# A change to a kernel

A Trainium2 kernel in raw Bass. Each change is traced through the code before it is run; then its result is given, and at the end why.

## The inputs

The reference program's inputs, by name, type and shape:

~~~text
x: float32 [4, 256, 256]
ctx_512: float32 [4, 256, 64]
g_xattn: float32 [2]
g_ffn: float32 [2]
L0_xattn_W_k: float32 [64, 64]
L0_xattn_b_k: float32 [64]
L0_xattn_ln_gamma: float32 [256]
L0_xattn_ln_beta: float32 [256]
L0_ffn_router_w: float32 [8, 256]
L0_ffn_gate_w: float32 [8, 688, 256]
L0_ffn_up_w: float32 [8, 688, 256]
L0_ffn_down_w: float32 [8, 256, 688]
L1_xattn_W: float32 [1, 128]
L1_xattn_b: float32 [1]
L1_ffn_gate_w: float32 [15, 256]
L1_ffn_w1: float32 [15, 176, 256]
L1_ffn_w2: float32 [15, 256, 176]
L1_ffn_w3: float32 [15, 176, 256]
L1_ffn_sw1: float32 [176, 256]
L1_ffn_sw2: float32 [256, 176]
L1_ffn_sw3: float32 [176, 256]
~~~

## The kernel

This version passes the check below. Parts that the changes do not touch are left out, as marked.

~~~python
import concourse.bass as bass
from concourse import mybir
from contextlib import ExitStack
P = 128
B, N, H, D = 4, 256, 256, 64
T = B * N
NT = T // P
NS = NT // 2
AT_ONCE = 4
KH = H // P
HALF = P // 2
E0, F0 = 8, 688
E1, F1 = 15, 176
def most_halves(experts):
    return min(experts * (T // HALF), (2 * T + (HALF - 1) * experts) // HALF)
def most_tiles(experts):
# ... lines 17 to 22 stand in the diff
CH0 = F0 // 2
GU0, GU1 = KH * 2 * F0, KH * 2 * F1
WD0, WD1 = NF0 * H, NF1 * H
GUALL = E0 * GU0
WDALL = E0 * WD0
def second_weights():
    had_gu = had_dn = 0
    for k in range(1, E0):
        gu, dn = min(E1 + 1, k * GU0 // GU1), min(E1 + 1, k * WD0 // WD1)
        if gu > had_gu or dn > had_dn:
            yield k, had_gu, gu, had_dn, dn
        had_gu, had_dn = gu, dn
C_ID = 0
C_LT = C_ID + P
C_SLOT = C_LT + E1 * E1
C_NH = C_SLOT + 2 * S1
# ... lines 39 to 45 stand in the diff
M_WK = M_CTX + T
M_WJ = M_WK + P
M_WI = M_WJ + P
# ... lines 49 to 54 left out
SIM_SCALE = float(N) ** -0.5
NEVER = -3.0e38
UNITS = 4096.0
def build(nc, x, xt, small, vecs, router, const_f, const_h, gu0, wd0, gu1, wd1, out):
    fp32, fp16, i32, u32 = mybir.dt.float32, mybir.dt.float16, mybir.dt.int32, mybir.dt.uint32
    ALU = mybir.AluOpType
    ACT = mybir.ActivationFunctionType
# ... lines 62 to 68 stand in the diff
    x_t = x.rearrange("(i p) h -> p i h", p=P)
    xt_t = xt.rearrange("p (b n) -> p b n", b=B)
    out_t = out.rearrange("(i p) h -> p i h", p=P)
    ctx = ExitStack()
    with ctx:
        def sb(name, shape, dt=fp32):
            return ctx.enter_context(nc.sbuf_tensor(name, shape, dt))
        def sem(name):
            return ctx.enter_context(nc.semaphore(name))
        wgu = sb("wgu", [P, GUALL])
        wdn = sb("wdn", [P, WDALL])
        rows3 = sb("rows3", [P, 3 * NT * H])
        xn, edge, xs = (rows3[:, n * NT * H:(n + 1) * NT * H].rearrange("p (i h) -> p i h", h=H) for n in range(3))
        stage_dn0 = rows3[:, NT * H - WD0:NT * H]
        stage_gu0 = rows3[:, NT * H:NT * H + GU0]
# ... lines 84 to 86 left out
        cf = sb("cf", [P, C_ALL])
        ch = sb("ch", [P, H_ALL], fp16)
        neg_mean = sb("neg_mean", [P, B])
        key_sum = sb("key_sum", [P, B])
# ... lines 91 to 94 left out
        edge_c = sb("edge_c", [P, 3])
        tanh_sum, edge_shift, edge_mean = (sb(x, [P, NT]) for x in ("tanh_sum", "edge_shift", "edge_mean"))
        z_scale, z_bias = sb("z_scale", [P, NT]), sb("z_bias", [P, NT])
        lower = sb("lower", [P, 2 * T])
        keys = edge.rearrange("d (b q) n -> d b q n", q=2)
        xT_all = xn.rearrange("p (b k) n -> p b k n", k=KH)
        values = lower[:, 0:T].rearrange("p (i d) -> p i d", d=P)
        kv = sb("kv", [P, NT, D])
        hh1 = kv[:].rearrange("p i d -> p (i d)")[:, 0:2 * NF1 * FC1].rearrange("p (r f) -> p r f", r=2)
# ... lines 104 to 109 stand in the diff
        mv = sb("mv", [P, NT, 2])
        ve = sb("ve", [P, NT])
        rs = sb("rs", [P, NT])
        mx = sb("mx", [P, NT])
        nmx = sb("nmx", [P, NT])
        sm = sb("sm", [P, NT])
        rc = sb("rc", [P, NT])
        cc = sb("cc", [P, NT])
        off = sb("off", [P, NT])
        x_in = sb("x_in", [P, RING, H])
        xT = sb("xT", [P, 2, H])
# ... lines 121 to 124 left out
        y_sb = sb("y_sb", [P, RING, H])
# ... lines 126 to 129 left out
        gu_copy = y_sb[:].rearrange("p r h -> p (r h)")[:, 0:4 * F1].rearrange("p (r f) -> p r f", f=2 * F1)
        free = (E1 + 1) * GU1
        y_got = wgu[:, free:free + 2 * NT * H].rearrange("p (i k h) -> p i k h", k=2, h=H)
        xnT = wgu[:, free + 2 * NT * H:free + 3 * NT * H].rearrange("p (i h) -> p i h", h=H)
        spare = free + 3 * NT * H
        stage_gu1 = wgu[:, spare:spare + 2 * GU1].rearrange("p (r f) -> p r f", f=GU1)
        stage_dn1 = wgu[:, spare + 2 * GU1:spare + 2 * GU1 + 2 * WD1].rearrange("p (r f) -> p r f", f=WD1)
        psum = [ctx.enter_context(nc.psum_tensor(f"bank{i}", [P, 512], fp32)) for i in range(8)]
        ident = cf[:, C_ID:C_ID + P]
        x_here = [sem(f"x_here{i}") for i in range(B)]
        xt_here = [sem(f"xt_here{i}") for i in range(B)]
        small_here, vec_here, router_here = sem("small_here"), sem("vec_here"), sem("router_here")
# ... lines 142 to 148 stand in the diff
        ones_ready, router_mean, router_ready = sem("ones_ready"), sem("router_mean"), sem("router_ready")
        gates_done = sem("gates_done")
# ... lines 151 to 154 left out
        base_stored, y_added = sem("base_stored"), sem("y_added")
        shares_ready, shares_turned, shares_done = (
            sem("shares_ready"), sem("shares_turned"), sem("shares_done"))
        x2_var, x2_rstd = sem("x2_var"), sem("x2_rstd")
# ... lines 159 to 166 stand in the diff
                   "parts": 3 * NT,
                   "L2": NT * E1, "R2": NT * E1, "top": NT * 8, "which": NT * 8}
        STAY = ("c12", "tok", "dst", "owner", "share", "ends")
        def work(name, *shape, dt=fp32):
            if name not in kept:
                most = LARGEST.get(name, S1)
                if name == "scmp":
                    kept[name] = lower[:, 0:most]
                elif name in STAY:
                    kept[name] = sb("route_" + name, [P, most], dt)
                else:
                    flat = lower[:, filled[0]:filled[0] + most]
# ... lines 179 to 189 left out
        class Mixture:
            def __init__(m, n, experts, tiles, chunks, wide, ahead):
                m.n, m.E, m.S, m.ahead = n, experts, tiles, ahead
# ... lines 193 to 198 stand in the diff
                m.xnT_done, m.xnT_copied = sem(f"xnT_done{n}"), sem(f"xnT_copied{n}")
                m.logits_done, m.picked = sem(f"logits_done{n}"), sem(f"picked{n}")
# ... lines 201 to 203 left out
                m.tokens_ready, m.targets_ready = sem(f"tokens_ready{n}"), sem(f"targets_ready{n}")
                m.experts_ready = sem(f"experts_ready{n}")
                m.rows_stored = sem(f"rows_stored{n}")
                m.x_loaded = [sem(f"x_loaded{n}{r}") for r in range(RING)]
# ... lines 208 to 218 stand in the diff
                m.oh, m.w12 = work("oh", 2, NT, W), work("w12", 2, NT, W)
                m.A = work("A", NT + 1, W, dt=fp16)
# ... lines 221 to 225 left out
                m.tok, m.dst, m.pad = work("tok", tiles, dt=i32), work("dst", tiles, dt=i32), work("pad", tiles)
# ... lines 227 to 234 left out
        share = work("share", S0)
        last_tile = work("ends", E0, dt=i32)
        rest, parts = work("rest", 2 * NT), work("parts", 3, 2 * NT, dt=fp16)
        split = rows3[:].bitcast(fp16)[:, 0:2 * NT * 3 * S0].rearrange(
            "p (i q s) -> p i q s", q=3, s=S0)
        turned = psum[7][:, 0:3 * S0]
        norms_ready, x4_made, x4_squared, z_terms = (
            sem("norms_ready"), sem("x4_made"), sem("x4_squared"), sem("z_terms"))
        mix = [Mixture(0, E0, S0, NF0, FC0, 1), Mixture(1, E1, S1, NF1, FC1, 2)]
# ... lines 244 to 259 left out
        def _(sp):
            for b in range(B):
                sp.dma_start(xT_all[:, b].rearrange("p k n -> p (k n)"), xt_t[:, b]).then_inc(xt_here[b], 16)
                sp.dma_start(xs[:, 2 * b:2 * b + 2, :], x_t[:, 2 * b:2 * b + 2, :]).then_inc(x_here[b], 16)
            sp.dma_start(router_sb[:], router).then_inc(router_here, 16)
            sp.dma_start(ch[:], const_h).then_inc(constb_here, 16)
            def load_expert(n):
                sp.dma_start(wgu[:, n * GU0:(n + 1) * GU0], gu0[n]).then_inc(w0_here[n], 16)
                sp.dma_start(wdn[0:FC0, n * WD0:(n + 1) * WD0], wd0[n]).then_inc(w0_here[n], 16)
            def mark_expert(n):
                sp.wait_ge(w0_here[n], 32)
                sp.nop().then_inc(w0_order, 1)
            for n in range(AT_ONCE):
                load_expert(n)
            for b in range(B):
                sp.wait_ge(x1_made, 2 * b + 2)
                sp.dma_start(sums_t[:, 2 * b:2 * b + 2, :], xs[:, 2 * b:2 * b + 2, :]).then_inc(base_stored, 16)
# ... lines 277 to 282 stand in the diff
            for n in range(AT_ONCE, E0):
                load_expert(n)
            for n in range(AT_ONCE, E0):
                mark_expert(n)
            for m in mix:
                if m is mix[1]:
                    for b in range(B):
                        sp.wait_ge(m.xn_ready, 2 * b + 2)
                        sp.dma_start(rows_t[:, 2 * b:2 * b + 2, :],
                                     xn[:, 2 * b:2 * b + 2, :]).then_inc(m.rows_stored, 16)
                if m is mix[0]:
                    for n, (k, gu_a, gu_z, dn_a, dn_z) in enumerate(second_weights()):
                        if n == 0:
                            sp.wait_ge(ends_ready, 1)
                        end = sp.value_load(last_tile[0:1, k - 1:k], min_val=1, max_val=S0)
                        sp.wait_ge(mix[0].y_done, end)
# ... lines 299 to 313 stand in the diff
                        sp.wait_ge(m.y_stored[r], landed(last, r))
                    for b in range(B):
                        sp.dma_start(y_got[:, 2 * b:2 * b + 2, :, :].rearrange("p i k h -> p i (k h)"),
                                     results_t[:, 2 * b:2 * b + 2, :]).then_inc(m.y_here[b], 16)
            for i in range(NT):
                sp.wait_ge(mix[1].x_new, i + 1)
                sp.dma_start(out_t[:, i, :], xs[:, i, :]).then_inc(out_stored, 16)
            sp.wait_ge(out_stored, 16 * NT)
        @block.gpsimd
        def _(pool):
            minus_half = cf[:, C_NH:C_NH + 1].to_broadcast([P, 2])
# ... lines 325 to 330 left out
            for b in range(1, B):
                rstd(b, s_var, s_rstd, fs)
                rstd(b - 1, mix[0].var, mix[0].rstd)
            rstd(B - 1, mix[0].var, mix[0].rstd)
            def gather(m, t):
                nc.gpsimd.indirect_dma_start(
                    out=x_in[:, t % RING, :], out_offset=None, in_=rows,
                    in_offset=bass.IndirectOffsetOnAxis(ap=m.tok[:, t:t + 1], axis=0)).then_inc(m.x_loaded[t % RING], 16)
            def scatter(m, s):
                if m.n == 0:
                    since(pool, y_added, 16 * s)
                    nc.gpsimd.indirect_dma_start(
                        out=sums, out_offset=bass.IndirectOffsetOnAxis(ap=m.dst[:, s:s + 1], axis=0),
                        in_=y_sb[:, s % RING, :], in_offset=None, compute_op=ALU.add).then_inc(y_added, 16)
                else:
                    nc.gpsimd.indirect_dma_start(
                        out=results, out_offset=bass.IndirectOffsetOnAxis(ap=m.dst[:, s:s + 1], axis=0),
                        in_=y_sb[:, s % RING, :], in_offset=None).then_inc(m.y_stored[s % RING], 16)
            def ready_to_gather(m):
                pool.wait_ge(m.tokens_ready, 1)
                pool.wait_ge(m.rows_stored, 16 * B)
            def exchange(m, begun):
                lead = m.ahead + 1 + RING
                for t in range(begun, lead):
                    since(pool, m.xT_done, t - RING + 1)
# ... lines 356 to 368 stand in the diff
                rstd(b, x2_var, x2_rstd)
            for b in range(B):
# ... lines 371 to 375 left out
        def _(act):
            act.dma_start(small_sb[:], small).then_inc(small_here, 16)
            act.dma_start(cf[:], const_f).then_inc(const_here, 16)
            act.dma_start(vec_sb[:], vecs.to_broadcast([P, V_ALL])).then_inc(vec_here, 16)
# ... lines 380 to 406 left out
            def copy_xnT(m, i, dst):
                act.wait_ge(m.xnT_done, i + 1)
                bank = 5 - i % 2 if m.n == 0 else i % 2
                nc.scalar.activation(dst, psum[bank][:, 0:H], ACT.Copy).then_inc(m.xnT_copied, 1)
            def edge_tanh(h):
                act.wait_ge(sj_done, h + 1)
                for i in range(4 * h, 4 * h + 4):
                    if i == 0:
                        act.wait_ge(si_copied, 1)
                    nc.scalar.activation(edge[:, i, :], psum[h][:, (i // 2 % 2) * N:(i // 2 % 2 + 1) * N],
                                         ACT.Tanh, bias=half_si[:, i:i + 1], scale=0.5,
                                         accum_out=tanh_sum[:, i:i + 1]).then_inc(edge_th, 1)
# ... lines 419 to 456 left out
            act.wait_ge(si_done, 1)
            nc.scalar.activation(half_si[:], psum[5][:, 0:NT], ACT.Copy, scale=0.5).then_inc(si_copied, 1)
            def tanh_half(m, t, r):
                if m.n == 0:
                    for c in range(2):
                        act.wait_ge(m.gu_done, 2 * t + c + 1)
# ... lines 463 to 465 left out
                else:
                    act.wait_ge(m.gu_done, t + 1)
                    since(act, m.h_made, t - 1)
                    late = t - m.S
                    nc.scalar.activation(th[:, r * F1:(r + 1) * F1], psum[r][:, 0:F1], ACT.Tanh,
                                         scale=rs[:, late:late + 1] if late >= NS else 1.0).then_inc(m.th_done, 1)
            def copy_hT(m, s, r):
                act.wait_ge(m.hT_done, s + 1)
                n = min(4, m.chunks) * P
                nc.scalar.activation(hT[0:m.wide, 0:n], psum[4][0:m.wide, 0:n], ACT.Copy,
                                     scale=0.5 / UNITS if m.n == 0 else 2.0).then_inc(m.hT_copied_a, 1)
            def second_owner(m, t):
                return act.value_load(m.owner[0:1, bass.ds(2 * t + 1, 1)], min_val=0, max_val=m.E - 1)
            def stage_down0(t):
                expert = second_owner(mix[0], t)
                weights_of(act, expert, t)
                nc.scalar.activation(stage_dn0[0:FC0, :], wdn[0:FC0, bass.ds(expert * WD0, WD0)],
# ... lines 483 to 489 stand in the diff
            for k in range(KH):
                col = (k * 4 + 2) * CH0
# ... lines 492 to 495 left out
            def step0(s, r):
                copy_hT(m, s, r)
                if s < m.S - 1:
# ... lines 499 to 501 left out
                act.wait_ge(m.y_done, s + 1)
                if s == 0:
                    act.wait_ge(shares_done, 1)
                since(act, y_added, 16 * (s - RING + 1))
                nc.scalar.activation(y_sb[:, r, :], psum[7][:, 0:H], ACT.Copy,
                                     scale=share[:, s:s + 1]).then_inc(m.y_copied, 1)
                if s < m.S - (2 if ONE_LAST else 1):
                    stage_down0(s + 1)
            steps(step0, m.S)
            edge_tanh(1)
            m1 = mix[1]
            def mix_rows(b):
                act.wait_ge(mix_ready, b + 1)
                for i in (2 * b, 2 * b + 1):
                    nc.scalar.activation(xn[:, i, :], xs[:, i, :], ACT.Identity, bias=nmx[:, i:i + 1],
                                         scale=cc[:, i:i + 1]).then_inc(mixed, 1)
# ... lines 518 to 520 left out
            def squares4(b):
                act.wait_ge(x4_made, 2 * b + 2)
# ... lines 523 to 542 left out
            for b in range(B):
                half_norm(b)
            def act_on_shared(i):
                act.wait_ge(m1.gu_done, i + 1)
# ... lines 547 to 552 left out
            def copy_z(i, t):
                act.wait_ge(m1.y_done, t + 1)
                if i == 0:
                    act.wait_ge(z_terms, 1)
                nc.scalar.activation(edge[:, i, :], psum[7][:, 0:H], ACT.Identity, bias=z_bias[:, i:i + 1],
                                     scale=z_scale[:, i:i + 1]).then_inc(z_copied, 1)
            def stage_down1(t):
# ... lines 560 to 567 stand in the diff
                    tanh_half(m1, i + 2, i % 2)
                copy_z(i, i)
                if i == 0:
# ... lines 571 to 575 left out
            def step1(s, r):
# ... lines 577 to 579 left out
                if s < m1.S:
                    act.wait_ge(m1.y_done, s + (NS + 1))
                    if s >= RING:
                        act.wait_ge(m1.y_stored[r], s * 4 - 4 * r)
                    nc.scalar.activation(y_sb[:, r, :], psum[7][:, 0:H], ACT.Copy).then_inc(m1.y_copied, 1)
                    if s < m1.S - 2:
                        stage_down1(s + 2)
                else:
                    copy_z(NS + s - m1.S, NS + s)
            steps(step1, LATE)
        @block.vector
        def _(dve):
            count = [0]
            def then(instruction):
                count[0] += 1
                instruction.then_inc(dve_step, 1)
                dve.wait_ge(dve_step, count[0])
            def did(instruction):
                count[0] += 1
                instruction.then_inc(dve_step, 1)
                return count[0]
            def after(n):
                dve.wait_ge(dve_step, n)
            def stats(src, b, eps, scale, signal):
# ... lines 604 to 609 left out
                nc.vector.tensor_scalar(ve[:, 2 * b:2 * b + 2], mv[:, 2 * b:2 * b + 2, 1], scale, eps,
                                        ALU.mult, ALU.add).then_inc(signal, 1)
            def rows_of_x(i):
                return xs[:, i, :]
            def floors(b):
                dve.wait_ge(x_here[b], 16)
                tiles = (2 * b, 2 * b + 1)
                ends = [did(nc.vector.bn_stats(st[:, i, :], rows_of_x(i))) for i in tiles]
                for i, end in zip(tiles, ends):
                    after(end)
                    last = did(nc.vector.bn_aggr(mv[:, i, :], st[:, i, :]))
                after(last)
                nc.vector.tensor_scalar(floor[:, 2 * b:2 * b + 2], mv[:, 2 * b:2 * b + 2, 1], LN_EPS,
                                        4 * SIM_EPS / SIM_SCALE ** 2, ALU.add, ALU.mult)
            def key_bank(h):
                return psum[3 + 3 * h][:, :].rearrange("d (b n) -> d b n", n=N)
            def key_means(h):
                dve.wait_ge(kvT_done, h + 1)
                then(nc.vector.tensor_reduce(out=key_sum[:, 2 * h:2 * h + 2], in_=key_bank(h), axis=X, op=ALU.add))
                nc.vector.tensor_scalar(neg_mean[:, 2 * h:2 * h + 2], key_sum[:, 2 * h:2 * h + 2], -1.0 / N, None,
                                        ALU.mult).then_inc(means_ready, 1)
            def gamma_keys(b):
                dve.wait_ge(keys_ready, b + 1)
                nc.vector.tensor_tensor(keys[:, b, 1, :], keys[:, b, 0, :], vec_sb[:, V_GAMMA:V_GAMMA + N],
# ... lines 634 to 639 stand in the diff
            dve.wait_ge(vec_here, 16)
            gamma_keys(0)
            floors(1)
# ... lines 643 to 647 left out
            def centre_router():
                dve.wait_ge(router_mean, 1)
                dve.wait_ge(router_here, 16)
                nc.vector.tensor_tensor(router_sb[:], router_sb[:],
                                        psum[7][:, N:N + E0 + E1].unsqueeze(1).to_broadcast([P, KH, E0 + E1]),
                                        ALU.add).then_inc(router_ready, 1)
            def norm_terms(b):
                two = slice(2 * b, 2 * b + 2)
                dve.wait_ge(mix[0].rstd, b + 1)
                nc.vector.scalar_tensor_tensor(out=off[:, two], in0=mv[:, two, 0], scalar=-1.0, in1=rs[:, two],
                                               op0=ALU.mult, op1=ALU.mult).then_inc(norms_ready, 1)
            def score_var(b):
                two = slice(2 * b, 2 * b + 2)
                dve.wait_ge(s_squared, 2 * b + 2)
                nc.vector.scalar_tensor_tensor(out=ve[:, two], in0=squares[:, two], scalar=1.0 / N,
                                               in1=floor[:, two], op0=ALU.mult, op1=ALU.add).then_inc(s_var, 1)
            def score_norm(b):
                tiles = (2 * b, 2 * b + 1)
                dve.wait_ge(s_rstd, b + 1)
                for i in tiles:
                    nc.vector.scalar_tensor_tensor(
                        out=z[:, i % 4, :], in0=psum[SCORES[i % 4]][:, N:2 * N], scalar=fs[:, i:i + 1],
                        in1=vec_sb[:, V_BETA:V_BETA + N], op0=ALU.mult, op1=ALU.add).then_inc(z_made, 1)
# ... lines 671 to 676 left out
            def attend(b):
# ... lines 678 to 682 left out
                for i in (2 * b, 2 * b + 1):
                    nc.vector.scalar_tensor_tensor(
                        out=xs[:, i, :], in0=z[:, i % 4, :], scalar=cc[:, i:i + 1], in1=xs[:, i, :],
                        op0=ALU.mult, op1=ALU.add).then_inc(x1_made, 1)
# ... lines 687 to 695 left out
            nc.vector.tensor_scalar(edge_c[:, 1:2], tg[:, 1:2], 0.4, None, ALU.mult).then_inc(edge_c_ready, 1)
# ... lines 697 to 706 left out
            def route(m):
# ... lines 708 to 712 left out
                def less_best(b):
                    two = slice(2 * b, 2 * b + 2)
# ... lines 715 to 735 left out
                nc.vector.tensor_tensor(m.A[:, 0:NT, :], m.oh[:, 0], m.oh[:, 1], ALU.add).then_inc(m.picked, 1)
# ... lines 737 to 759 left out
                with nc.allow_low_precision("the places are whole numbers below 4096"):
                    then(nc.vector.tensor_reduce(out=m.place, in_=m.w12.rearrange("p k i e -> p (k i) e"),
                                                 axis=X, op=ALU.add))
                then(nc.vector.tensor_scalar(m.hi, m.place, 7, None, ALU.logical_shift_right))
                nc.vector.tensor_scalar(m.lo, m.place, P - 1, None, ALU.bitwise_and)
                then(nc.vector.tensor_tensor(
                    hi1[:, :, 0:m.S], slots[:, 0:m.S].unsqueeze(1).to_broadcast([P, 2 * NT, m.S]),
                    m.hi.unsqueeze(2).to_broadcast([P, 2 * NT, m.S]), ALU.is_equal))
                for i in range(2 * NT):
                    nc.vector.tensor_scalar(lo1[:, i, :], ch[:, H_LO:H_LO + P], m.lo[:, i:i + 1], val32[:, i:i + 1],
                                            ALU.is_equal, ALU.mult).then_inc(m.onehots_ready, 1)
            def tokens(m):
                dve.wait_ge(m.inverse_done, 1)
                then(nc.vector.tensor_scalar(m.dst, m.inverse, -1.0, 0.0, ALU.add, ALU.max))
                nc.vector.tensor_scalar(m.tok, m.dst, 1, None, ALU.logical_shift_right).then_inc(m.tokens_ready, 1)
            def owners(m):
                E = m.E
                then(nc.vector.tensor_tensor(m.incl, m.base, m.tl, ALU.add))
                then(nc.vector.tensor_tensor(
                    m.scmp[0:1], cf[0:1, C_SLOT:C_SLOT + 2 * m.S].unsqueeze(2).to_broadcast([1, 2 * m.S, E - 1]),
                    m.incl[0:1, 0:E - 1].unsqueeze(1).to_broadcast([1, 2 * m.S, E - 1]), ALU.is_ge))
                then(nc.vector.tensor_reduce(out=m.ownf[0:1, :], in_=m.scmp[0:1], axis=X, op=ALU.add))
                nc.vector.tensor_copy(m.owner[0:1, :], m.ownf[0:1, :]).then_inc(m.experts_ready, 1)
            def targets(m):
# ... lines 784 to 790 stand in the diff
                    nc.vector.scalar_tensor_tensor(out=m.dst, in0=m.inverse, scalar=-1.0, in1=m.pad,
                                                   op0=ALU.add, op1=ALU.add).then_inc(m.targets_ready, 1)
            def weights(m):
                dve.wait_ge(m.exps, m.n + 1)
                if m.n == 0:
                    then(nc.vector.tensor_scalar(m.den, m.ed, 1.0, None, ALU.add))
                else:
                    then(nc.vector.tensor_reduce(out=m.den, in_=m.L2, axis=X, op=ALU.add))
                then(nc.vector.reciprocal(m.p1, m.den))
                if m.n == 0:
                    then(nc.vector.tensor_scalar(m.c1, m.p1, tg[:, 2:3], UNITS, ALU.mult, ALU.mult))
                else:
                    then(nc.vector.tensor_scalar(m.c1, m.p1, tg[:, 3:4], None, ALU.mult))
                then(nc.vector.tensor_tensor(m.c2, m.c1, m.ed, ALU.mult))
# ... lines 805 to 809 left out
            def split_shares(m):
                c12 = m.c12.rearrange("p k i -> p (k i)")
                then(nc.vector.tensor_copy(parts[:, 0], c12))
# ... lines 813 to 815 left out
                dve.wait_ge(m.rows_stored, 16 * B)
# ... lines 817 to 821 left out
            def sum_shares():
# ... lines 823 to 825 left out
                nc.vector.tensor_tensor(share, share, mix[0].pad, ALU.mult).then_inc(shares_done, 1)
            def copy_hT(m, s, r):
                dve.wait_ge(m.hT_done, s + 1)
                nc.vector.tensor_scalar(hT[0:m.wide, 4 * P:NF0 * P], psum[5][0:m.wide, 0:(NF0 - 4) * P], 0.5 / UNITS, None,
                                        ALU.mult).then_inc(m.hT_copied_v, 1)
            def hidden(m, t, r, half_step, halves=(0, 1)):
# ... lines 832 to 841 left out
                else:
# ... lines 843 to 845 left out
                    nc.vector.scalar_tensor_tensor(out=hh1[:, r, 0:F1], in0=th[:, cols], scalar=1.0,
                                                   in1=psum[r][:, 0:F1], op0=ALU.add,
# ... lines 848 to 851 left out
            def copy_xT(m, t, r):
                dve.wait_ge(m.xT_done, t + 1)
                nc.vector.tensor_copy(xT[:, r, :], psum[6][:, 0:H]).then_inc(m.xT_copied, 1)
# ... lines 855 to 862 left out
            def stage_gate_up1(t):
                expert = second_owner(mix[1], t)
                nc.vector.tensor_copy(stage_gu1[:, t % 2, :], wgu[:, bass.ds(expert * GU1 + GU1, GU1)]
# ... lines 866 to 872 stand in the diff
            then(nc.vector.tensor_scalar(m.pad, m.inverse, 1.0, None, ALU.max))
            copy_xT(m, 0, 0)
# ... lines 875 to 882 left out
            stage_gate_up0(1, expert, 1)
            then(nc.vector.tensor_scalar(m.incl[0:1], m.incl[0:1], 1.0, None, ALU.add))
# ... lines 885 to 890 stand in the diff
                    copy_xT(m, s + 2, r % 2)
                    expert = second_owner(m, s + 2)
                    weights_of(dve, expert, s + 2)
                if s < m.S - 1:
                    hidden(m, s + 1, r, m.half, (0,))
                if s < m.S - 2:
                    stage_gate_up0(s + 2, expert, 0)
                if s < m.S - 1:
# ... lines 899 to 904 stand in the diff
                ends = [did(nc.vector.scalar_tensor_tensor(
                    out=xs[:, i, :], in0=y_got[:, i, 0, :], scalar=m.c1[:, i:i + 1], in1=xs[:, i, :],
                    op0=ALU.mult, op1=ALU.add)) for i in (2 * b, 2 * b + 1)]
                for i, end in zip((2 * b, 2 * b + 1), ends):
                    after(end)
                    nc.vector.scalar_tensor_tensor(
# ... lines 911 to 953 stand in the diff
                nc.vector.scalar_tensor_tensor(
                    out=m1.L2, in0=m1.L2, scalar=2.0, in1=rs[:].unsqueeze(2).to_broadcast([P, NT, E1]),
                    op0=ALU.mult, op1=ALU.mult).then_inc(m1.shifted, 1)
                nc.vector.tensor_tensor(z_bias[:], mv[:, :, 0], edge_mean[:], ALU.add)
                nc.vector.scalar_tensor_tensor(out=z_scale[:], in0=rs[:], scalar=tg[:, 3:4], in1=rs[:],
                                               op0=ALU.mult, op1=ALU.mult).then_inc(z_terms, 1)
            def hidden_early(i):
# ... lines 961 to 965 left out
                nc.vector.scalar_tensor_tensor(out=hh1[:, i % 2, 0:F1], in0=th_early[:, i, :], scalar=1.0,
                                               in1=gate_up[:, 0:F1], op0=ALU.add, op1=ALU.mult).then_inc(half_shared, 1)
# ... lines 968 to 970 left out
            def add_early(i):
                dve.wait_ge(z_copied, i + 1)
                nc.vector.tensor_tensor(xs[:, i, :], edge[:, i, :], xs[:, i, :], ALU.add).then_inc(z_added, 1)
            route(m1)
            hidden_early(0)
            tokens(m1)
            scale_scores()
# ... lines 978 to 985 stand in the diff
            hidden_early(3)
            stage_gate_up1(1)
# ... lines 988 to 996 left out
            def step1(s, r):
                if s < m1.S - 3:
# ... lines 999 to 1001 left out
                if s < m1.S - 4:
# ... lines 1003 to 1006 left out
            def add_late(i):
                dve.wait_ge(z_copied, i + 1)
                nc.vector.tensor_tensor(xs[:, i, :], edge[:, i, :], xs[:, i, :], ALU.add).then_inc(late_added, 1)
# ... lines 1010 to 1020 left out
        def _(pe):
            mm = nc.tensor.matmul
# ... lines 1023 to 1060 left out
            def turn_x4(i):
                pe.wait_ge(x4_made, i + 1)
# ... lines 1063 to 1098 left out
            def edges(h):
                mm(psum[h][:, :], wj, ctx_all[:, h * 512:(h + 1) * 512], start=True,
                   stop=True).then_inc(sj_done, 1)
# ... lines 1102 to 1115 left out
            pe.wait_ge(oT_copied, B)
# ... lines 1117 to 1130 left out
            last.then_inc(si_done, 1)
# ... lines 1132 to 1139 left out
            def turn_h(m, s, r):
                rows = hh if m.n == 0 else hh1[:, r, :]
                pe.wait_ge(m.h_made, (s + 1) * (2 if m.n == 0 else 1))
                if m.n == 0 and s == 0:
                    pe.wait_ge(si_copied, 1)
                for j in range(m.chunks):
                    bank, col = (4, j * P) if j < 4 else (5, (j - 4) * P)
# ... lines 1147 to 1149 left out
            def down(m, s, first, second):
                pe.wait_ge(m.hT_copied_a, s + 1)
                if m.n == 0:
                    pe.wait_ge(m.hT_copied_v, s + 1)
# ... lines 1154 to 1157 left out
                last.then_inc(m.y_done, 1)
# ... lines 1159 to 1161 left out
            def gate_up0(t, r):
# ... lines 1163 to 1166 left out
                for c in range(2):
# ... lines 1168 to 1177 left out
                    last.then_inc(m.gu_done, 1)
            def down0(s, r):
# ... lines 1180 to 1183 left out
                if ONE_LAST and s == m.S - 1:
                    down(m, s, lambda j: wdn[0:FC0, bass.ds(at + j * H, H)], None)
                else:
                    pe.wait_ge(m.dn_staged, s + 1)
                    down(m, s, lambda j: wdn[0:FC0, bass.ds(at + j * H, H)],
                         lambda j: stage_dn0[0:FC0, j * H:(j + 1) * H])
# ... lines 1190 to 1194 left out
            for i in range(2 * NT):
                last = mm(turned, lo1[:, i, :], split[:, i].rearrange("p q s -> p (q s)"),
                          start=(i == 0), stop=(i == 2 * NT - 1))
            last.then_inc(shares_turned, 1)
            def step0(s, r):
                turn_h(m, s, r)
                if s < m.S - 2:
                    turn_x(m, s + 2, (r + 2) % RING)
                if s < m.S - 1:
                    gate_up0(s + 1, (r + 1) % 2)
# ... lines 1205 to 1212 stand in the diff
                for k in range(KH):
                    for part, w in ((FIRST, first), (SECOND, second)):
                        last = mm(psum[r][part, 0:2 * F1], src[:, k * P:(k + 1) * P][:, part], w(k),
                                  start=(k == 0), stop=(k == KH - 1))
                last.then_inc(m1.gu_done, 1)
# ... lines 1218 to 1221 left out
            def gate_up_slots(t, r):
                at = owner(m1, t) * GU1 + GU1
                pe.wait_ge(m1.xT_copied, t + 1)
# ... lines 1225 to 1231 stand in the diff
                if i + 1 < NT:
# ... lines 1233 to 1240 stand in the diff
                    pe.wait_ge(m1.th_done, i - 1)
                gate_up_shared(i % 2, xnT[:, i, :])
            inverse(m1)
            def down_shared(t):
                def weights(j):
                    return wdn[0:FC1, j * H:(j + 1) * H]
# ... lines 1247 to 1259 left out
            def step1(s, r):
# ... lines 1261 to 1265 left out
                elif s < LATE - 2:
                    gate_up_shared(r % 2, xnT[:, NS + s + 2 - m1.S, :])
                if s == 0:
                    pe.wait_ge(z_copied, NS)
                since(pe, m1.y_copied, min(s, m1.S))
                if s < m1.S:
                    at = owner(m1, s) * WD1 + WD1
                    pe.wait_ge(m1.dn_staged, s + 1)
                    down(m1, s + NS, lambda j: wdn[0:FC1, bass.ds(at + j * H, H)],
                         lambda j: stage_dn1[0:FC1, s % 2, j * H:(j + 1) * H])
                else:
                    pe.wait_ge(z_copied, NS + s - m1.S)
                    down_shared(s + NS)
            steps(step1, LATE)
def _constants():
    import numpy as np
    c = np.zeros((P, C_ALL), np.float32)
    c[:, C_ID:C_ID + P] = np.eye(P)
    c[:, C_LT:C_LT + E1 * E1] = np.tril(np.ones((E1, E1)), -1).ravel()
    c[:, C_SLOT:C_SLOT + 2 * S1] = np.arange(2 * S1)
    c[:, C_NH] = -0.5
    token = P * np.arange(NT)[None, :] + np.arange(P)[:, None]
# ... lines 1288 to 1293 stand in the diff
def kernel(**inputs):
    import numpy as np
# ... lines 1296 to 1301 left out
    small[0:D, M_CTX:M_CTX + T] = a["ctx_512"].reshape(T, D).T
    small[D, M_CTX:M_CTX + T] = 1.0
    for half in (M_WK, M_WK + D):
        small[0:D, half:half + D] = a["L0_xattn_W_k"].T
# ... lines 1306 to 1310 left out
    router = np.concatenate([a["L0_ffn_router_w"], a["L1_ffn_gate_w"]], 0).T.reshape(KH, P, E0 + E1)
    def split(w, halves):
        e, f, _ = w.shape
# ... lines 1314 to 1317 left out
    gu1 = np.stack([split(shared_first(a["L1_ffn_w1"], a["L1_ffn_sw1"]), 1),
# ... lines 1319 to 1341 left out
~~~

## The check

Each version is built for the chip and then run in the instruction-level simulator with its race detector on. The run must end, and the outputs must be finite and agree with the reference within bounds. A version can fail by a data race, a semaphore race, a deadlock, NaN or inf, wrong values, a read of memory that it has not written, or a refusal by the build. The simulator fills memory that was never written with NaN and refuses most reads of bytes that still belong to an earlier tile.

## Change 1, to the kernel above

~~~diff
--- before.py
+++ after.py
@@ -17,6 +17,7 @@
     return -(-most_halves(experts) // 2)
 S0, S1 = most_tiles(E0), most_tiles(E1)
 ONE_LAST = most_halves(E0) < 2 * S0
+ADDED = S0 - 2
 LATE = S1 + NT - NS
 NF0, NF1 = -(-F0 // P), -(-F1 // P)
 FC0, FC1 = 120, 96
@@ -39,7 +40,8 @@
 C_VAL = C_NH + 1
 C_PAD = C_VAL + 2 * NT
 C_JUNK = C_PAD + S1
-C_ALL = C_JUNK + 1
+C_HALF = C_JUNK + 1
+C_ALL = C_HALF + 1
 H_TRI, H_ONE, H_LO, H_ALL = 0, P, 2 * P, 3 * P
 RING = 4
 M_CTX = 0
@@ -62,7 +64,7 @@
     X = mybir.AxisListType.X
     rows = nc.dram_tensor("rows", (T, H), fp32).ap()
     results = nc.dram_tensor("results", (2 * T + S1 * P, H), fp32).ap()
-    sums = nc.dram_tensor("sums", (T + P, H), fp32).ap()
+    sums = nc.dram_tensor("sums", (2 * (T + P), H), fp32).ap()
     sums_t = sums.rearrange("(i p) h -> p i h", p=P)
     rows_t = rows.rearrange("(i p) h -> p i h", p=P)
     results_t = results[0:2 * T, :].rearrange("(i p k) h -> p i (k h)", p=P, k=2)
@@ -104,6 +106,8 @@
         half_si = sb("half_si", [P, NT])
         half_b = sb("half_b", [P, NT])
         pT = sb("pT", [P, 2, H])
+        block_of = sb("block_of", [P, NT])
+        is_here = lower[:, 0:2 * T].rearrange("p (q i n) -> p q i n", q=2, i=NT)
         oT = lower[:, T:2 * T].rearrange("p (i n) -> p i n", n=P)
         z = sb("z", [P, 4, N])
         st = sb("st", [P, NT, 6])
@@ -142,7 +146,8 @@
         const_here, constb_here = sem("const_here"), sem("constb_here")
         w0_here = [sem(f"w0_here{i}") for i in range(E0)]
         w0_order, first_staged, ends_ready = sem("w0_order"), sem("first_staged"), sem("ends_ready")
-        w1_here = [sem(f"w1_here{i}") for i, _ in enumerate(second_weights())]
+        w1_here = sem("w1_here")
+        W1_ALL = 16 * sum((gu_z > gu_a) + (dn_z > dn_a) for _, gu_a, gu_z, dn_a, dn_z in second_weights())
         out_stored = sem("out_stored")
         kvT_done, kv_done, kv_copied = sem("kvT_done"), sem("kv_done"), sem("kv_copied")
         means_ready, keys_ready, gamma_keys_ready = sem("means_ready"), sem("keys_ready"), sem("gamma_keys_ready")
@@ -159,8 +164,9 @@
         mix_ready, mixed = sem("mix_ready"), sem("mixed")
         half_shared, gu_copied, z_copied, z_added, late_added = (
             sem("half_shared"), sem("gu_copied"), sem("z_copied"), sem("z_added"), sem("late_added"))
-        sj_done, si_done, si_copied, edge_th, edge_c_ready, edge_ready = (
-            sem("sj_done"), sem("si_done"), sem("si_copied"), sem("edge_th"), sem("edge_c_ready"), sem("edge_ready"))
+        sj_done, si_done, si_copied, edge_th, edge_c_ready = (
+            sem("sj_done"), sem("si_done"), sem("si_copied"), sem("edge_th"), sem("edge_c_ready"))
+        marked, rest_done, zero_made = sem("marked"), sem("rest_done"), sem("zero_made")
         kept, filled = {}, [0]
         LARGEST = {"oh": 2 * NT * E1, "w12": 2 * NT * E1, "A": (NT + 1) * E1,
                    "lt": E1 * E1, "scmp": 2 * S1 * (E1 - 1), "owner": 2 * S1, "ownf": 2 * S1, "place": 2 * NT, "c12": 2 * NT, "rest": 2 * NT, "share": S0, "lo": 2 * NT, "hi": 2 * NT,
@@ -193,6 +199,8 @@
                 m.chunks, m.wide = chunks, wide
                 m.logits = [psum[bank][:, 0:2 * experts].rearrange("p (i e) -> p i e", e=experts)
                             for bank in ((2, 7, 0, 1) if n == 0 else (4, 5, 3, 6))]
+                if n == 1:
+                    m.late_rows = [psum[bank][:, :].rearrange("p (j h) -> p j h", j=2) for bank in (4, 5, 3, 6)]
                 m.ranks = psum[0 if n == 0 else 2][:, 0:(NT + 1) * experts].rearrange("p (i e) -> p i e", e=experts)
                 m.inverse = psum[3][:, 0:tiles]
                 m.var, m.rstd, m.xn_ready = sem(f"var{n}"), sem(f"rstd{n}"), sem(f"xn_ready{n}")
@@ -208,11 +216,14 @@
                 m.xT_done, m.xT_copied = sem(f"xT_done{n}"), sem(f"xT_copied{n}")
                 m.gu_done, m.th_done, m.h_made = sem(f"gu_done{n}"), sem(f"th_done{n}"), sem(f"h_made{n}")
                 m.hT_done = sem(f"hT_done{n}")
-                m.hT_copied_a, m.hT_copied_v = sem(f"hT_copied_a{n}"), sem(f"hT_copied_v{n}")
+                m.hT_copied_a = sem(f"hT_copied_a{n}")
+                if n == 0:
+                    m.hT_copied_v = sem("hT_copied_v")
                 m.y_done, m.y_copied = sem(f"y_done{n}"), sem(f"y_copied{n}")
                 m.y_stored = [sem(f"y_stored{n}{r}") for r in range(RING if n else 0)]
                 m.y_here = [sem(f"y_here{n}{b}") for b in range(B)]
-                m.x_new = sem(f"x_new{n}")
+                if n == 1:
+                    m.x_new = sem("x_new")
                 m.half = sem(f"half{n}")
                 m.gu_staged, m.dn_staged = sem(f"gu_staged{n}"), sem(f"dn_staged{n}")
                 W, k2 = experts, 2 * NT
@@ -277,6 +288,9 @@
                 sp.wait_ge(mix[0].xn_ready, 2 * b + 2)
                 sp.dma_start(rows_t[:, 2 * b:2 * b + 2, :], xn[:, 2 * b:2 * b + 2, :]).then_inc(mix[0].rows_stored, 16)
             sp.dma_start(sums_t[:, NT, :], xs[:, NT - 1, :]).then_inc(base_stored, 16)
+            sp.wait_ge(zero_made, 1)
+            sp.dma_start(sums_t[:, NT + 1:2 * NT + 2, :],
+                         y_sb[:, 0:1, :].to_broadcast([P, NT + 1, H])).then_inc(base_stored, 16)
             for n in range(AT_ONCE):
                 mark_expert(n)
             sp.wait_ge(mix[0].x_loaded[1], 16)
@@ -299,15 +313,20 @@
                         if gu_z > gu_a:
                             sp.dma_start(
                                 wgu[:, gu_a * GU1:gu_z * GU1].rearrange("p (e n) -> p e n", n=GU1),
-                                gu1[gu_a:gu_z].rearrange("e p n -> p e n")).then_inc(w1_here[n], 16)
+                                gu1[gu_a:gu_z].rearrange("e p n -> p e n")).then_inc(w1_here, 16)
                         if dn_z > dn_a:
                             sp.dma_start(
                                 wdn[0:FC1, dn_a * WD1:dn_z * WD1].rearrange("p (e n) -> p e n", n=WD1),
-                                wd1[dn_a:dn_z].rearrange("e p n -> p e n")).then_inc(w1_here[n], 16)
+                                wd1[dn_a:dn_z].rearrange("e p n -> p e n")).then_inc(w1_here, 16)
                 if m is mix[0]:
-                    sp.wait_ge(y_added, 16 * S0)
+                    sp.wait_ge(y_added, 16 * ADDED)
+                    sp.wait_ge(m.gu_done, 2 * S0)
                     for b in range(B):
                         sp.dma_start(xs[:, 2 * b:2 * b + 2, :], sums_t[:, 2 * b:2 * b + 2, :]).then_inc(m.y_here[b], 16)
+                        if b == 1:
+                            sp.wait_ge(m.y_done, S0 - 1)
+                        sp.dma_start(xn[:, 2 * b:2 * b + 2, :],
+                                     sums_t[:, NT + 1 + 2 * b:NT + 3 + 2 * b, :]).then_inc(m.y_here[b], 16)
                 else:
                     for r in range(RING):
                         last = (m.S - 1 - r) // RING * RING + r
@@ -356,13 +375,14 @@
                     gather(m, t)
                 pool.wait_ge(m.targets_ready, 1)
                 if m.n == 0:
-                    pool.wait_ge(base_stored, 16 * (B + 1))
+                    pool.wait_ge(base_stored, 16 * (B + 2))
                 for s in range(m.S):
                     if s + lead < m.S:
                         pool.wait_ge(m.xT_done, s + lead - RING + 1)
                         gather(m, s + lead)
-                    pool.wait_ge(m.y_copied, s + 1)
-                    scatter(m, s)
+                    if m.n == 1 or s < ADDED:
+                        pool.wait_ge(m.y_copied, s + 1)
+                        scatter(m, s)
             ready_to_gather(mix[0])
             exchange(mix[0], 0)
             for b in range(B):
@@ -483,7 +503,7 @@
                                      ACT.Copy).then_inc(mix[0].dn_staged, 1)
             m = mix[0]
             act.wait_ge(m.experts_ready, 1)
-            act.wait_ge(base_stored, 16 * (B + 1))
+            act.wait_ge(base_stored, 16 * (B + 2))
             act.wait_ge(m.rows_stored, 16 * B)
             expert = second_owner(m, 0)
             weights_of(act, expert, 0)
@@ -560,8 +580,7 @@
                 expert = second_owner(m1, t)
                 nc.scalar.activation(stage_dn1[0:FC1, t % 2, :], wdn[0:FC1, bass.ds(expert * WD1 + WD1, WD1)],
                                      ACT.Copy).then_inc(m1.dn_staged, 1)
-            for n, (_, gu_a, gu_z, dn_a, dn_z) in enumerate(second_weights()):
-                act.wait_ge(w1_here[n], 16 * (gu_z > gu_a) + 16 * (dn_z > dn_a))
+            act.wait_ge(w1_here, W1_ALL)
             for i in range(NS):
                 copy_hT(m1, i, i % 2)
                 if i >= NS - 2:
@@ -634,6 +653,7 @@
                                         ALU.mult).then_inc(gamma_keys_ready, 1)
             nc.vector.memset(filler, -1.0 / H).then_inc(ones_ready, 1)
             nc.vector.memset(hh[:, F0:NF0 * FC0], 0.0)
+            nc.vector.memset(y_sb[:, 0, :], 0.0).then_inc(zero_made, 1)
             floors(0)
             key_means(0)
             key_means(1)
@@ -784,7 +804,8 @@
                 if m.n == 0:
                     then(nc.vector.tensor_scalar(m.pad, m.inverse, 0.0, cf[:, C_JUNK:C_JUNK + 1],
                                                  ALU.is_equal, ALU.mult))
-                    nc.vector.tensor_tensor(m.dst, m.tok, m.pad, ALU.add).then_inc(m.targets_ready, 1)
+                    nc.vector.scalar_tensor_tensor(out=m.dst, in0=m.tok, scalar=cf[:, C_HALF:C_HALF + 1], in1=m.pad,
+                                                   op0=ALU.add, op1=ALU.add).then_inc(m.targets_ready, 1)
                 else:
                     then(nc.vector.scalar_tensor_tensor(out=m.pad, in0=m.inverse, scalar=0.0,
                                                         in1=cf[:, C_PAD:C_PAD + m.S], op0=ALU.is_equal, op1=ALU.mult))
@@ -866,7 +887,7 @@
                                       ).then_inc(mix[1].gu_staged, 1)
             m = mix[0]
             dve.wait_ge(m.experts_ready, 1)
-            dve.wait_ge(base_stored, 16 * (B + 1))
+            dve.wait_ge(base_stored, 16 * (B + 2))
             expert = second_owner(m, 0)
             weights_of(dve, expert, 0)
             stage_gate_up0(0, expert, 0)
@@ -885,6 +906,14 @@
             then(nc.vector.tensor_copy(last_tile[0:1], m.incl[0:1]))
             then(nc.vector.tensor_scalar(last_tile[0:1], last_tile[0:1], 1, None, ALU.logical_shift_right))
             nc.vector.tensor_scalar(last_tile[0:1], last_tile[0:1], 1, None, ALU.max).then_inc(ends_ready, 1)
+            def mark_tokens(q):
+                tile = ADDED + q
+                then(nc.vector.scalar_tensor_tensor(
+                    out=block_of[:], in0=cf[:, C_SLOT:C_SLOT + NT], scalar=-float(P),
+                    in1=m.tok[:, tile:tile + 1].to_broadcast([P, NT]), op0=ALU.mult, op1=ALU.add))
+                nc.vector.tensor_tensor(
+                    is_here[:, q], ch[:, H_LO:H_LO + P].unsqueeze(1).to_broadcast([P, NT, P]),
+                    block_of[:].unsqueeze(2).to_broadcast([P, NT, P]), ALU.is_equal).then_inc(marked, 1)
             def step0(s, r):
                 copy_hT(m, s, r)
                 if s < m.S - 2:
@@ -899,6 +928,8 @@
                     hidden(m, s + 1, r, m.half, (1,))
                 if s < m.S - 2:
                     stage_gate_up0(s + 2, expert, 1)
+                if 2 <= s < 4:
+                    mark_tokens(s - 2)
             steps(step0, m.S)
             def combine(m, b):
                 dve.wait_ge(m.y_here[b], 16)
@@ -911,43 +942,60 @@
                         out=xs[:, i, :], in0=y_got[:, i, 1, :], scalar=m.c2[:, i:i + 1], in1=xs[:, i, :],
                         op0=ALU.mult, op1=ALU.add).then_inc(m.x_new, 1)
             m1 = mix[1]
+            def two_sums(b):
+                dve.wait_ge(mix[0].y_here[b], 32)
+                for i in (2 * b, 2 * b + 1):
+                    last = did(nc.vector.tensor_tensor(xs[:, i, :], xn[:, i, :], xs[:, i, :], ALU.add))
+                return last
             def second(b):
-                dve.wait_ge(mix[0].y_here[b], 16)
+                if b >= 2:
+                    dve.wait_ge(mix[0].y_here[b], 32)
+                dve.wait_ge(rest_done, b + 1)
+                rest = m1.late_rows[b]
+                for i in (2 * b, 2 * b + 1):
+                    last = did(nc.vector.tensor_tensor(xs[:, i, :], rest[:, i % 2, :], xs[:, i, :], ALU.add))
+                after(last)
                 stats(rows_of_x, b, LN_EPS, 1.0, x2_var)
             def mix_terms(b):
                 two = slice(2 * b, 2 * b + 2)
                 dve.wait_ge(x2_rstd, b + 1)
                 then(nc.vector.tensor_scalar(cc[:, two], rs[:, two], edge_c[:, 1:2], 1.0, ALU.mult, ALU.add))
-                nc.vector.scalar_tensor_tensor(out=nmx[:, two], in0=mv[:, two, 0], scalar=-1.0, in1=cc[:, two],
-                                               op0=ALU.mult, op1=ALU.mult).then_inc(mix_ready, 1)
+                then(nc.vector.tensor_tensor(nmx[:, two], mv[:, two, 0], cc[:, two], ALU.mult))
+                nc.vector.scalar_tensor_tensor(out=nmx[:, two], in0=nmx[:, two], scalar=-1.0, in1=edge_shift[:, two],
+                                               op0=ALU.mult, op1=ALU.add).then_inc(mix_ready, 1)
             def add_edge(b):
-                dve.wait_ge(edge_ready, 2 * b + 2)
                 for i in (2 * b, 2 * b + 1):
                     dve.wait_ge(mixed, i + 1)
-                    nc.vector.tensor_tensor(xs[:, i, :], edge[:, i, :], xn[:, i, :], ALU.add).then_inc(x4_made, 1)
+                    nc.vector.scalar_tensor_tensor(out=xs[:, i, :], in0=edge[:, i, :], scalar=edge_c[:, 0:1],
+                                                   in1=xn[:, i, :], op0=ALU.mult, op1=ALU.add).then_inc(x4_made, 1)
             def half_var(b):
                 two = slice(2 * b, 2 * b + 2)
                 dve.wait_ge(x4_squared, 2 * b + 2)
                 nc.vector.tensor_scalar(ve[:, two], squares[:, two], 4.0 / H, 4.0 * LN_EPS,
                                         ALU.mult, ALU.add).then_inc(m1.var, 1)
-            dve.wait_ge(edge_c_ready, 1)
-            for h in range(2):
+            def edge_shifts(h):
                 four = slice(4 * h, 4 * h + 4)
                 dve.wait_ge(edge_th, 4 * h + 4)
                 then(nc.vector.tensor_scalar(edge_shift[:, four], tanh_sum[:, four], edge_c[:, 2:3], None, ALU.mult))
-                for i in range(4 * h, 4 * h + 4):
-                    nc.vector.tensor_scalar(edge[:, i, :], edge[:, i, :], edge_c[:, 0:1], edge_shift[:, i:i + 1],
-                                            ALU.mult, ALU.add).then_inc(edge_ready, 1)
                 nc.vector.tensor_scalar(edge_mean[:, four], edge_shift[:, four], -1.0, edge_c[:, 0:1], ALU.mult, ALU.add)
+            dve.wait_ge(edge_c_ready, 1)
+            edge_shifts(0)
+            added = (two_sums(0), two_sums(1))
+            after(added[0])
             second(0)
+            after(added[1])
             second(1)
             mix_terms(0)
-            for b in range(B):
-                if b + 2 < B:
-                    second(b + 2)
-                if b + 1 < B:
-                    mix_terms(b + 1)
-                add_edge(b)
+            edge_shifts(1)
+            second(2)
+            add_edge(0)
+            mix_terms(1)
+            second(3)
+            add_edge(1)
+            mix_terms(2)
+            mix_terms(3)
+            add_edge(2)
+            add_edge(3)
             def scale_scores():
                 dve.wait_ge(m1.rstd, B)
                 nc.vector.scalar_tensor_tensor(out=m1.d, in0=m1.d, scalar=2.0, in1=rs[:], op0=ALU.mult, op1=ALU.mult)
@@ -978,8 +1026,7 @@
             hidden_early(1)
             owners(m1)
             dve.wait_ge(m1.experts_ready, 1)
-            for n, (_, gu_a, gu_z, dn_a, dn_z) in enumerate(second_weights()):
-                dve.wait_ge(w1_here[n], 16 * (gu_z > gu_a) + 16 * (dn_z > dn_a))
+            dve.wait_ge(w1_here, W1_ALL)
             hidden_early(2)
             stage_gate_up1(0)
             copy_xT(m1, 0, 0)
@@ -1205,8 +1252,6 @@
                 else:
                     edges(0)
                 down0(s, r)
-                if s == m.S - 1:
-                    edges(1)
             steps(step0, m.S)
             m1 = mix[1]
             def gate_up1(r, src, first, second):
@@ -1225,7 +1270,31 @@
                 pe.wait_ge(m1.gu_staged, t + 1)
                 gate_up1(r, xT[:, r, :], lambda k: wgu[:, bass.ds(at + k * 2 * F1, 2 * F1)],
                          lambda k: stage_gu1[:, t % 2, k * 2 * F1:(k + 1) * 2 * F1])
-            pe.wait_ge(mix[0].y_copied, S0)
+            def add_rest(b):
+                pe.wait_ge(mix[0].y_copied, S0)
+                rest = m1.late_rows[b]
+                if b >= 2:
+                    pe.wait_ge(mix[0].y_here[b], 32)
+                for j in range(2):
+                    i = 2 * b + j
+                    if j == 1:
+                        first_rest(i)
+                    if b >= 2:
+                        mm(rest[:, j, :], ident, xn[:, i, :], start=False, stop=False)
+                    last = mm(rest[:, j, :], is_here[0:HALF, 1, i, :], y_sb[0:HALF, (S0 - 1) % RING, :],
+                              start=False, stop=True)
+                last.then_inc(rest_done, 1)
+            def first_rest(i):
+                mm(m1.late_rows[i // 2][:, i % 2, :], is_here[:, 0, i, :], y_sb[:, (S0 - 2) % RING, :],
+                   start=True, stop=False)
+            pe.wait_ge(marked, 2)
+            pe.wait_ge(mix[0].y_copied, S0 - 1)
+            for b in range(B):
+                first_rest(2 * b)
+            add_rest(0)
+            edges(1)
+            for b in range(1, B):
+                add_rest(b)
             pe.wait_ge(edge_th, NT)
             turn_x4(0)
             for i in range(NT):
@@ -1233,8 +1302,7 @@
                     turn_x4(i + 1)
                 logits(m1, i, xnT[:, i, :])
             ranks(m1)
-            for n, (_, gu_a, gu_z, dn_a, dn_z) in enumerate(second_weights()):
-                pe.wait_ge(w1_here[n], 16 * (gu_z > gu_a) + 16 * (dn_z > dn_a))
+            pe.wait_ge(w1_here, W1_ALL)
             for i in range(NS):
                 if i >= 2:
                     pe.wait_ge(gu_copied, i - 1)
@@ -1288,6 +1356,7 @@
     c[:, C_VAL:C_VAL + 2 * NT] = np.concatenate([2 * token + 1, 2 * token + 2], 1)
     c[:, C_PAD:C_PAD + S1] = 2 * T + 1 + P * np.arange(S1)[None] + np.arange(P)[:, None]
     c[:, C_JUNK] = T + np.arange(P)
+    c[HALF:, C_HALF] = T + P
     half = np.concatenate([np.triu(np.ones((P, P)), 1), np.ones((P, P)),
                            np.broadcast_to(np.arange(P), (P, P))], 1)
     return c, half.astype(np.float16)
~~~

### Trace

1. Hunks, in order.
- `ADDED = S0 - 2`; constant column `C_HALF`; `sums` doubled to 2*(T+P) rows.
- New `block_of` [P,8]; `is_here` is a view of all 2T columns of `lower`.
- One `w1_here` with `W1_ALL`; `edge_ready` dropped; `marked`, `rest_done`, `zero_made` added.
- `late_rows` on banks 4,5,3,6. `hT_copied_v` exists only for mixture 0, `x_new` only for mixture 1.
- SP stores zeros into the second half of `sums`, waits for 18 scatters, and loads both halves into `xs` and `xn`. Pool scatters only s<18.
- `base_stored` waits become 16*(B+2). DVE zeroes `y_sb[:, 0, :]`. `m.dst` gets a half offset.
- `mark_tokens` runs at s=2,3; `two_sums`, `second`, `mix_terms`, `add_edge`, `edge_shifts` are reordered.
- PE moves `edges(1)` and adds `first_rest` and `add_rest`.

2. Constants. T=1024. most_halves(8)=(2048+504)//64=39, so S0=20, ONE_LAST is true and ADDED=18. For 15 experts: 2993//64=46, so S1=23. Tiles 18 and 19 use `y_sb` slots 2 and 3.

3. `sums` bounds. `sums_t` has 2304/128=18 tiles. The zero store covers tiles 9..17, nine tiles, matching `to_broadcast([P, NT + 1, H])`. The largest target is an empty slot on partition 127: tok 0 + C_HALF 1152 + C_JUNK 1151 = 2303, the last row. Loads for b=3 take tiles 15:17, inside the zeroed range. A token held by both halves of one tile now gets two different rows, so the scatter repeats no real index. The Trainium skill's DMA page says a repeated index loses an addend; this change avoids that.

4. Semaphore totals. `base_stored`: 4 + 1 + 1 DMAs = 96 = 16*(B+2), and every printed wait uses the total. `y_here[b]` of mixture 0 gets two DMAs and is awaited only at 32. `w1_here` is awaited only at `W1_ALL`, the sum of exactly the DMAs that the two `if` lines issue. The DMA page warns that intermediate values on a shared semaphore prove nothing; none of these three is awaited at one. `y_added` stays serial by `since(pool, y_added, 16 * s)`. ACT needs at most 16*(19-3)=256 of the 288 produced, so no starvation.

5. Zero source. Could ACT overwrite slot 0 of `y_sb` while the zero DMA reads it? ACT passes `act.wait_ge(base_stored, 16 * (B + 2))` before its steps. SP reads after `zero_made`. Closed, as far as the printed uses of `y_sb` go.

6. Can loads overwrite staging? In rows3, xn is 0:2048, edge 2048:4096, xs 4096:6144. `stage_gu0` spans 2048:4800 and reaches xs. SP waits `gu_done` at 40, which is PE's last read of it. `stage_dn0` spans 512:2048, xn tiles 2..7. The xn load for b=0 touches columns 0:512 only, where `split` lay (480 words), and `split` was read before step 0. For b=1 SP waits `y_done` at 19. Tile 19 has `second` None, and ACT's last `stage_down0` is tile 18. Closed by `sp.wait_ge(m.y_done, S0 - 1)`.

7. `is_here` over `lower`. Which mixture 0 tables could still be live at s=2? `tok`, `dst`, `owner`, `c12`, `share` and `ends` are in STAY, outside `lower`. `incl` is consumed by the `last_tile` copy under `then`. If `lo1` lies there, PE's last read is for `shares_turned`, which precedes its step 0. DVE at s=2 has passed a `copy_hT` that needs PE's turn_h(0). Mixture 1's route rewrites `lower` only after `add_edge(3)`, hence after `rest_done` 4. Lines 221-225 are left out, so whether a row of `A` must survive is unseen.

8. Mark arithmetic. block_of = tok - 128*i, compared with 0..127, gives one 1 per slot. m.tok is i32 broadcast and H_LO fp16, both legal vector inputs, and values stay under 4096. Row i of `is_here` as lhsT is [slots, tokens], rhs [slots, 256]: the right product. Empty slots mark token 0. Their share comes from one-hot sums, zero for an empty slot, so the scaled row is a finite zero. Tile 19 uses `[0:HALF]` on both operands, so the unused upper half is not read. `block_of` is rewritten at s=3 after its read.

9. PSUM. Banks 4 and 5 held hT; down(19) waited `hT_copied_a` and `hT_copied_v` at 20, so both are free. Bank 3, if used by gate and up, is read before h_made 40, which turn_h(19) awaited. Bank 6 holds xT, whose copy must precede the last gate_up0; its wait is left out. `first_rest(2 * b)` starts all four banks. The j=1 start clears the bank's bits, but j=0 is already complete and nothing adds to it later, so its data stays. DVE reads bank b after `rest_done` b+1, by when PE works on another bank. The logits reuse of bank 4 needs x4_made 1, which DVE issues after second(0). For bank 5, logits 2 needs x4_made 3, after second(3). No collision.

10. `y_sb` reads by PE. Tile 18 is read after `y_copied` 19, tile 19 after 20. `gu_copy` spans columns 0:704, slots 0,1 and part of 2. Its users follow m1.gu_done, behind PE's rest matmuls in program order; scatters 16 and 17 are behind `y_here`. Closed.

11. Sums. b<2: xs + xn by `two_sums`, then + rest. b>=2: PE adds xn by `ident`, then DVE adds rest. Each share appears once. `after(added[0])` and `after(last)` order the same-engine reads. ACT rewrites xn only after `mix_ready`, which follows `rest_done`.

12. Edge terms. Before: edge*c0 + shift + xn. Now the shift enters through nmx = -mean*cc + shift, and c0 through `add_edge`. Same value. Tiles 0..3 are covered by edge_th 4, tiles 4..7 by `edge_shifts(1)` before `add_edge(2)`. z_bias still reads `edge_mean`.

13. Deadlock? PE: marked 2 comes from DVE s=3; y_copied 20 from ACT; then edges(1), needed by edge_tanh(1); then y_here[2] from SP, which needs scatters, gu_done 40 and y_done 19. DVE's edge_shifts(1) waits on edge_th 8, reached after add_rest(0), independent of DVE. add_edge(0) needs mixed 2, from mix_ready 1; add_edge(1) needs mix_ready 2, which precedes it. ACT's exact interleave of mix_rows and squares4 is left out, but nothing DVE awaits in this block needs squares. No cycle in the printed lines.

14. Space grows by 32 bytes for `block_of` and 4 for `cf`. Names dropped (`edge_ready`, `x_new0`) have no printed remaining use.

15. Weighing. No printed line yields a fault. The riskiest new access is the xn load over `stage_dn0`, closed by `sp.wait_ge(m.y_done, S0 - 1)`; next is `is_here` over the routing scratch, closed for the visible tables by STAY. The forecast is a pass, with the unseen routing lines as remaining risk.

Verdict before the run: it passes the check (chance of passing: 80 in 100).

### Result

The version passed the check. It also gave the right result on a Trainium2 chip.

## Why change 1 passed

A near version failed with a data race:

~~~text
RaceCondition: Single-core race (core 0)
WRITE(rows3) without proper synchronization with prior op READ(rows3) which is PE instruction #812, but this WRITE is only synchronized with PE instructions through #798. The current op is SDMA packets on HWDGE queue of SP (qSPDynamicHW) engines 0,1,2,3,4,5,6,7,8,9,10,11,12,13,14,15 (#47 on engine 0).
Prior Instruction I-7235 :  PE Matmult out=[dt.float32@bank1_set+32768:[[512, 64], [1, 344]]] in=[dt.float32@rows3_set+3768:[[6144, 128], [1, 344]], dt.float32@xT_set+448:[[512, 128], [1, 64]]] start_tensor_calc=False stop_tensor_calc=True tile_size=(128, 64) tile_position=(0, 64)  update:S[gu_done0]++1
[cut]
~~~

From that version to this one:

~~~diff
--- before.py
+++ after.py
@@ -321,4 +321,5 @@
                 if m is mix[0]:
                     sp.wait_ge(y_added, 16 * ADDED)
+                    sp.wait_ge(m.gu_done, 2 * S0)
                     for b in range(B):
                         sp.dma_start(xs[:, 2 * b:2 * b + 2, :], sums_t[:, 2 * b:2 * b + 2, :]).then_inc(m.y_here[b], 16)
~~~

The place most easily broken is SP's reload of `xs` while mixture 0 still runs. `stage_gu0` starts at column 2048 of `rows3` and holds GU0 = 2752 columns, up to 4800. `xs` starts at 4096, so 704 columns overlap.

`sp.wait_ge(y_added, 16 * ADDED)` covers 18 scatters. These imply `y_copied` 18 and so PE's `down` for tile 17. In PE's `step0`, `gate_up0(s + 1, ...)` stands before `down0(s, r)`, so tile 18's gate and up are covered but tile 19's are not. `sp.wait_ge(m.gu_done, 2 * S0)` asks for 40, both chunks of all 20 tiles.

The near version lacks only that wait. Its message names an SP DMA write to `rows3` against a PE read at column 3768, 344 wide: 3768 to 4111, of which 4096 to 4111 lie in `xs`. The moving operand's partner at `xT` + 448 is slot 1, the parity of tile 19 (likely that tile). The write was ordered only through PE #798, the read is #812.

The rule, from the message and the code: a DMA write must wait on a semaphore that covers the last read, by an engine other than its issuer, of the bytes it replaces. The xn loads have their own guard, `sp.wait_ge(m.y_done, S0 - 1)`, over `stage_dn0`.

The trace in hindsight. The forecast was right. Step 6 decided it: it found that `stage_gu0` spans 2048:4800, "and reaches xs", and closed this with `gu_done` at 40; the near version shows what happens without it. Step 15 ranked the `stage_dn0` overlap first, which has its own wait; no run here removes that one.

Steps 7, 9 and 13 rested partly on left-out lines: rows of `A` in `lower`, the `xT` wait before the last `gate_up0`, and ACT's interleave. The simulator pass settles these for the checker; the correct chip result shows no harm in that run.

To carry over. When a reload is moved ahead of the last tiles, compare the byte ranges of aliased staging buffers with the reload's target, and check that its waits cover the last tile's reads, not only the last scatter counted.
